# Rebalancing engine work in a fused attention and MoE kernel: query/key high parts, the FFN's closing layer norm, gate timing, and the order of the maxima DMAs

A Trainium2 kernel in raw Bass, reviewed for correctness before it was run.

## The reference

~~~python
import numpy as np
import jax
import jax.numpy as jnp
def _softmax(x, axis=-1):
    return jax.nn.softmax(x, axis=axis)
def _gelu(x):
    return jax.nn.gelu(x, approximate=True)
def _silu(x):
    return jax.nn.silu(x)
def _sigmoid(x):
    return jax.nn.sigmoid(x)
def _layernorm(x, axis=-1, eps=1e-05):
    m = jnp.mean(x, axis=axis, keepdims=True)
    v = jnp.var(x, axis=axis, keepdims=True)
    return (x - m) / jnp.sqrt(v + eps)
def _scatter_add(tgt, idx, src, axis=0):
    return tgt.at[idx].add(src)
def _segment_sum(src, seg, n):
    return jax.ops.segment_sum(src, seg, n)
kernel_name = 'mk_sandwich_d1_jaxref_r8_c62636'
def setup_inputs(seed: int=0):
    np.random.seed(seed)
    _w = jnp.asarray
    def _L0_attn_setup():
        import jax, jax.numpy as jnp
        import numpy as np
        EMBED_DIM = 128
        NUM_HEADS = 16
        HEAD_DIM = EMBED_DIM // NUM_HEADS
        SEQ_LEN = 128
        BATCH = 4
        MAX_REL_POS = 2
        def _rel_index(length_q, length_k):
            q = jnp.arange(length_q)[:, None]
            k = jnp.arange(length_k)[None, :]
            return jnp.clip(k - q, -MAX_REL_POS, MAX_REL_POS) + MAX_REL_POS
        key = jax.random.key(seed)
        ks = jax.random.split(key, 12)
        s = 1.0 / np.sqrt(EMBED_DIM)
        x = jax.random.normal(ks[0], (BATCH, SEQ_LEN, EMBED_DIM), dtype=jnp.float32)
        W_q = jax.random.normal(ks[1], (EMBED_DIM, EMBED_DIM), dtype=jnp.float32) * s
        b_q = jnp.zeros((EMBED_DIM,), dtype=jnp.float32)
        W_k = jax.random.normal(ks[2], (EMBED_DIM, EMBED_DIM), dtype=jnp.float32) * s
        b_k = jnp.zeros((EMBED_DIM,), dtype=jnp.float32)
        W_v = jax.random.normal(ks[3], (EMBED_DIM, EMBED_DIM), dtype=jnp.float32) * s
        b_v = jnp.zeros((EMBED_DIM,), dtype=jnp.float32)
        W_o = jax.random.normal(ks[4], (EMBED_DIM, EMBED_DIM), dtype=jnp.float32) * s
        b_o = jnp.zeros((EMBED_DIM,), dtype=jnp.float32)
        lim = float(np.sqrt(6.0 / (2 * MAX_REL_POS + 1 + HEAD_DIM)))
        rel_k_table = jax.random.uniform(ks[5], (2 * MAX_REL_POS + 1, HEAD_DIM), jnp.float32, -lim, lim)
        rel_v_table = jax.random.uniform(ks[6], (2 * MAX_REL_POS + 1, HEAD_DIM), jnp.float32, -lim, lim)
        return {'x': x, 'W_q': W_q, 'b_q': b_q, 'W_k': W_k, 'b_k': b_k, 'W_v': W_v, 'b_v': b_v, 'W_o': W_o, 'b_o': b_o, 'rel_k_table': rel_k_table, 'rel_v_table': rel_v_table}
    _L0_attn_in = _L0_attn_setup()
    def _L0_ffn_setup():
        import jax, jax.numpy as jnp
        import numpy as np
        D_MODEL = 128
        H_SHARED = 256
        H_ROUTED = 128
        N_EXPERTS = 8
        TOP_K = 2
        key = jax.random.key(seed)
        ks = jax.random.split(key, 8)
        B, T = (2, 256)
        sc_d = 1.0 / np.sqrt(D_MODEL)
        sc_hs = 1.0 / np.sqrt(H_SHARED)
        sc_hr = 1.0 / np.sqrt(H_ROUTED)
        return {'x': jax.random.normal(ks[0], (B, T, D_MODEL), dtype=jnp.float32), 'router_w': jax.random.normal(ks[1], (N_EXPERTS, D_MODEL), dtype=jnp.float32) * sc_d, 'router_bias': jnp.zeros((N_EXPERTS,), dtype=jnp.float32), 'sw1': jax.random.normal(ks[2], (D_MODEL, H_SHARED), dtype=jnp.float32) * sc_d, 'sw3': jax.random.normal(ks[3], (D_MODEL, H_SHARED), dtype=jnp.float32) * sc_d, 'sw2': jax.random.normal(ks[4], (H_SHARED, D_MODEL), dtype=jnp.float32) * sc_hs, 'ew1': jax.random.normal(ks[5], (N_EXPERTS, D_MODEL, H_ROUTED), dtype=jnp.float32) * sc_d, 'ew2': jax.random.normal(ks[6], (N_EXPERTS, H_ROUTED, D_MODEL), dtype=jnp.float32) * sc_hr}
    _L0_ffn_in = _L0_ffn_setup()
    _d = {'L0_attn_x': _L0_attn_in['x'], 'L0_attn_W_q': _L0_attn_in['W_q'], 'L0_attn_b_q': _L0_attn_in['b_q'], 'L0_attn_W_k': _L0_attn_in['W_k'], 'L0_attn_b_k': _L0_attn_in['b_k'], 'L0_attn_W_v': _L0_attn_in['W_v'], 'L0_attn_b_v': _L0_attn_in['b_v'], 'L0_attn_W_o': _L0_attn_in['W_o'], 'L0_attn_b_o': _L0_attn_in['b_o'], 'L0_attn_rel_k_table': _L0_attn_in['rel_k_table'], 'L0_attn_rel_v_table': _L0_attn_in['rel_v_table'], 'L0_ffn_router_w': _L0_ffn_in['router_w'], 'L0_ffn_router_bias': _L0_ffn_in['router_bias'], 'L0_ffn_sw1': _L0_ffn_in['sw1'], 'L0_ffn_sw3': _L0_ffn_in['sw3'], 'L0_ffn_sw2': _L0_ffn_in['sw2'], 'L0_ffn_ew1': _L0_ffn_in['ew1'], 'L0_ffn_ew2': _L0_ffn_in['ew2']}
    _x0 = _d['L0_attn_x']
    _d['L0_attn_x'] = jax.random.normal(jax.random.fold_in(jax.random.key(seed), 1), (16, 512, 128), dtype=_x0.dtype)
    del _x0
    return _d
def reference(L0_attn_x, L0_attn_W_q, L0_attn_b_q, L0_attn_W_k, L0_attn_b_k, L0_attn_W_v, L0_attn_b_v, L0_attn_W_o, L0_attn_b_o, L0_attn_rel_k_table, L0_attn_rel_v_table, L0_ffn_router_w, L0_ffn_router_bias, L0_ffn_sw1, L0_ffn_sw3, L0_ffn_sw2, L0_ffn_ew1, L0_ffn_ew2):
    def _L0_attn_ref(x, W_q, b_q, W_k, b_k, W_v, b_v, W_o, b_o, rel_k_table, rel_v_table):
        import jax, jax.numpy as jnp
        import numpy as np
        EMBED_DIM = 128
        NUM_HEADS = 16
        HEAD_DIM = EMBED_DIM // NUM_HEADS
        SEQ_LEN = 128
        BATCH = 4
        MAX_REL_POS = 2
        def _rel_index(length_q, length_k):
            q = jnp.arange(length_q)[:, None]
            k = jnp.arange(length_k)[None, :]
            return jnp.clip(k - q, -MAX_REL_POS, MAX_REL_POS) + MAX_REL_POS
        B, S, E = x.shape
        H, D = (NUM_HEADS, HEAD_DIM)
        scale = jnp.sqrt(jnp.asarray(D, x.dtype))
        Q = x @ W_q + b_q
        K = x @ W_k + b_k
        V = x @ W_v + b_v
        Qh = Q.reshape(B, S, H, D).transpose(0, 2, 1, 3)
        Kh = K.reshape(B, S, H, D).transpose(0, 2, 1, 3)
        Vh = V.reshape(B, S, H, D).transpose(0, 2, 1, 3)
        scores = jnp.einsum('bhqd,bhkd->bhqk', Qh, Kh)
        idx = _rel_index(S, S)
        rel_k = rel_k_table[idx]
        scores = (scores + jnp.einsum('bhqd,qkd->bhqk', Qh, rel_k)) / scale
        causal = jnp.tril(jnp.ones((S, S), dtype=bool))
        scores = jnp.where(causal[None, None], scores, jnp.asarray(-1000000000.0, scores.dtype))
        attn = jax.nn.softmax(scores, axis=-1)
        out = jnp.einsum('bhqk,bhkd->bhqd', attn, Vh)
        rel_v = rel_v_table[idx]
        out = out + jnp.einsum('bhqk,qkd->bhqd', attn, rel_v)
        out = out.transpose(0, 2, 1, 3).reshape(B, S, E)
        return out @ W_o + b_o
    def _L0_ffn_ref(x, router_w, router_bias, sw1, sw3, sw2, ew1, ew2):
        import jax, jax.numpy as jnp
        import numpy as np
        D_MODEL = 128
        H_SHARED = 256
        H_ROUTED = 128
        N_EXPERTS = 8
        TOP_K = 2
        B, T, C = x.shape
        xf = x.reshape(-1, C)
        shared_out = jax.nn.silu(xf @ sw1) * (xf @ sw3) @ sw2
        s = jax.nn.sigmoid((xf @ router_w.T).astype(jnp.float32))
        sel_scores = s + router_bias.astype(jnp.float32)
        _, topk_idx = jax.lax.top_k(sel_scores, TOP_K)
        s_sel = jnp.take_along_axis(s, topk_idx, axis=1)
        denom = s_sel.sum(axis=1, keepdims=True)
        gates = jnp.where(denom > 1e-09, s_sel / (denom + 1e-09), 1.0 / TOP_K).astype(x.dtype)
        one_hot = jax.nn.one_hot(topk_idx, N_EXPERTS, dtype=x.dtype)
        comb = jnp.einsum('nke,nk->ne', one_hot, gates)
        h = jax.nn.gelu(jnp.einsum('nd,edh->neh', xf, ew1), approximate=False)
        y = jnp.einsum('neh,ehd->ned', h, ew2)
        routed_out = jnp.einsum('ned,ne->nd', y, comb)
        return (shared_out + routed_out).reshape(B, T, C)
    x = L0_attn_x
    x = x + _layernorm(_L0_attn_ref(_layernorm(x, axis=-1), L0_attn_W_q, L0_attn_b_q, L0_attn_W_k, L0_attn_b_k, L0_attn_W_v, L0_attn_b_v, L0_attn_W_o, L0_attn_b_o, L0_attn_rel_k_table, L0_attn_rel_v_table), axis=-1)
    x = x + _layernorm(_L0_ffn_ref(_layernorm(x, axis=-1), L0_ffn_router_w, L0_ffn_router_bias, L0_ffn_sw1, L0_ffn_sw3, L0_ffn_sw2, L0_ffn_ew1, L0_ffn_ew2), axis=-1)
    return x
_drawn_inputs = setup_inputs
def setup_inputs(seed=0):
    import zlib
    import numpy as np
    out = dict(_drawn_inputs(seed))
    spreads = {'L0_attn_b_q': (0.0, 0.1),
     'L0_attn_b_k': (0.0, 0.1),
     'L0_attn_b_v': (0.0, 0.1),
     'L0_attn_b_o': (0.0, 0.1),
     'L0_ffn_router_bias': (0.0, 0.1)}
    factors = {}
    for name, (base, spread) in spreads.items():
        noise = np.random.default_rng([zlib.crc32(name.encode()), seed]).standard_normal(out[name].shape)
        drawn = base * np.exp(spread * noise) if base else spread * noise
        out[name] = jnp.asarray(drawn.astype(out[name].dtype))
    for name, factor in factors.items():
        out[name] = (out[name] * factor).astype(out[name].dtype)
    return out
~~~

## The kernel before

This version passed the check below.

Parts that the change does not touch are left out, as marked.

~~~python
from contextlib import ExitStack
import numpy as np
import concourse.bass as bass
from concourse import mybir
F32 = mybir.dt.float32
F16 = mybir.dt.float16
BF16 = mybir.dt.bfloat16
U32 = mybir.dt.uint32
F32R = mybir.dt.float32r
ALU = mybir.AluOpType
ACT = mybir.ActivationFunctionType
AX = mybir.AxisListType
P = 128
NSEQ, SEQ = 16, 512
NT = SEQ // P
H, D = 16, 8
NPAIR, NGRP = H // 2, H // 4
SCALE = float(D) ** -0.5
EPS = 1e-5
M_UNIT = 16.0
MASKED = -1e30
TERMS = 4
STACK = TERMS * D
M_ROW = P - 2
PBUF = 4
NE, HR, HS = 8, 128, 256
NC = HS // P
DIAG = P + 1
WIDTH = [SEQ - P * kt for kt in range(NT)]
START = [sum(WIDTH[:kt]) for kt in range(NT)]
PCOLS = sum(WIDTH)
SLOTS = NPAIR * NT * 2
AT = {"av2": 2, "e_sums": 6, "m1": 10, "s_tok": 14, "av3": 18, "v": 20, "xT": 24, "oT": 28, "oproj": 32,
      "qk": 36, "av0": 38, "m0": 42, "av1": 52, "xn2": 57, "logits": 61}
STAGE = {"av2": "C", "e_sums": "A", "m1": "B", "s_tok": "A", "av3": "C", "v": "A", "oT": "C", "xT": "F",
         "oproj": "C", "qk": "F", "av0": "B", "m0": "A", "av1": "B", "xn2": "C", "logits": "C"}
STAGE.update({f"s{i}": "A" for i in range(NPAIR * NT)})
WIDE_ORDER = [what for _, what in sorted([(AT[w], w) for w in ("v", "oT", "xT", "oproj", "qk")]
                                         + [(2 * i + 1.5, f"s{i}") for i in range(NPAIR * NT)])]
MISC_ORDER = sorted((w for w in AT if w not in WIDE_ORDER), key=AT.get)
LOOP0, LOOP_STEPS = 3, NSEQ - 4 - (NSEQ - 4) % 2
CHAIN_DVE, CHAIN_POOL = 37, 14
class Step:
    def __init__(self, t0, u=None):
        self.t0, self.u = t0, u
        self.F, self.A, self.B, self.C = self._on(t0).values()
        self.f, self.a, self.b, self.c = t0, t0 - 1, t0 - 2, t0 - 3
    @staticmethod
    def _on(t):
        return {stage: 0 <= t - lag < NSEQ for lag, stage in enumerate("FABC")}
    def seq(self, s0):
        return s0 if self.u is None else self.u * 2 + s0
    def at(self, count, rate):
        return count if self.u is None else self.u * (2 * rate) + count
    def _uses(self, order, what):
        before = sum(self._on(t)[STAGE[w]] for t in range(self.t0) for w in order)
        return before + sum(self._on(self.t0)[STAGE[w]] for w in order[:order.index(what)])
    def misc(self, what):
        return self.at(self._uses(MISC_ORDER, what), len(MISC_ORDER))
    def wide(self, what):
        n = self._uses(WIDE_ORDER, what)
        return self.at(n, len(WIDE_ORDER)), n % 2
    def wide_before(self, what):
        n = self._uses(WIDE_ORDER, what) // 2
        return n if self.u is None else self.u * len(WIDE_ORDER) + n
# ... lines 66 to 73 left out
class Ffn:
    def __init__(self, s0, u=None):
        self.s0, self.u = s0, u
    def seq(self, s0):
        return s0 if self.u is None else self.u * 2 + s0
    def at(self, extra, rate):
        n = rate * self.s0 + extra
        return n if self.u is None else self.u * (2 * rate) + n
def ffn_steps(eng, body):
    body(Ffn(0))
    body(Ffn(1))
    with eng.Fori(0, (NSEQ - 4) // 2) as u:
        body(Ffn(2, u))
        body(Ffn(3, u))
    body(Ffn(NSEQ - 2))
    body(Ffn(NSEQ - 1))
UNITS = [("c", 0), ("e", 0), ("e", 1), ("e", 2), ("c", 1)] + [("e", e) for e in range(3, NE)]
CHAIN_FFN = 41
LAG = 2
EXPERT_POS = [UNITS.index(("e", e)) for e in range(NE)]
def hid(f, i):
    return (f.s0 * len(UNITS) + i) % 4
class Own:
    def __init__(self, eng, sem, per_step):
        self.eng, self.sem, self.per_step, self.n, self.base = eng, sem, per_step, 0, None
    def begin(self, st):
        if st.t0 == LOOP0:
# ... lines 101 to 114 left out
    def end(self):
        if LOOP0 <= self.st.t0 < NSEQ and self.per_step != self.n - self.first:
            raise AssertionError((self.n - self.first, self.per_step))
    def mark(self, ins):
        ins.then_inc(self.sem, 1)
        self.n += 1
    def settle(self, apart=None):
        self.eng.wait_ge(self.sem, self.st.at(self.n, self.per_step))
        if apart is not None:
            self.eng.sem_inc(apart, 1)
def need(eng, sem, value):
    if not isinstance(value, int) or value > 0:
        eng.wait_ge(sem, value)
# ... lines 128 to 130 left out
def block_kernel(nc, x, W_q, b_q, W_k, b_k, W_v, b_v, W_o, b_o, rel_k, rel_v,
                 router_w, router_bias, sw1, sw3, sw2, ew1, ew2, out):
    ctx = ExitStack()
    with ctx:
        def sb(name, shape, dt=F32):
            return ctx.enter_context(nc.sbuf_tensor(name, shape, dt))
        def sem(name):
            return ctx.enter_context(nc.semaphore(name))
# ... lines 139 to 170 left out
        xnT_dram = nc.dram_tensor("xnT_dram", [NSEQ, P, SEQ], F32, kind="Internal").ap()
# ... lines 172 to 238 left out
        with ExitStack() as attention:
            def sb_attention(name, shape, dt=F32):
                return attention.enter_context(nc.sbuf_tensor(name, shape, dt))
# ... lines 242 to 257 left out
        fT = sb("fT", [P, SEQ])
        f_tok = sb("f_tok", [P, SEQ])
        result = sb("result", [P, SEQ])
        ps_exp = [ctx.enter_context(nc.psum_tensor(f"ps_exp{i}", [P, SEQ], F32)) for i in range(2)]
        ps_wide = [ctx.enter_context(nc.psum_tensor(f"ps_wide{i}", [P, 2, SEQ], F32)) for i in range(2)]
        ps_av = ctx.enter_context(nc.psum_tensor("ps_av", [P, SEQ], F32))
        ps_misc = ctx.enter_context(nc.psum_tensor("ps_misc", [P, SEQ], F32))
        names = """attn_loaded const_made const_ready x_loaded0 x_loaded1 x_loaded2 dve_own pool_own wide_full wide_free0 wide_free1
            misc_full misc_free stats1 xn_ready qk_ready qk_split e_ready
            stacks00 stacks01 stacks10 stacks11 v_ready near_ready k_zeros v_rows bias_full bias_ready k_rows q_rows m16_ready mrow0 mrow1 d_ready p_ready
            exp_full exp_done p_masked av_full av_copied o_ready stats2
            x1_ready stats3 xn2_ready xnT_stored
            ffn_loaded ffn_const attn_over xe_loaded0 xe_loaded1 xe_split w_split chosen_ready gateT_full gateT_ready front_full
            uv_full tanh_ready act_ready hidden_ready uv_free gates_full second_done fT_ready f_tok_full f_tok_ready
            passed_sp passed_pool passed_dve passed_pe stats4 rstd4 z4_ready out_ready stored dve_own2 pool_own2""".split()
        S = {n: sem(n) for n in names}
        x_loaded = [S["x_loaded0"], S["x_loaded1"], S["x_loaded2"]]
        stacks = [[S[f"stacks{par}{half}"] for half in range(2)] for par in range(2)]
        mrow = [S["mrow0"], S["mrow1"]]
        wide_free = [S["wide_free0"], S["wide_free1"]]
        N_ATTN_LOADS = 4 + 1 + 8 + 1 + 5
        N_CONST_MADE, N_POOL_CONST, N_CONST = 10, 7, 7 + 10
        x_v = x.rearrange("b (i p) d -> p b i d", p=P)
        out_v = out.rearrange("b (i p) d -> p b i d", p=P)
# ... lines 282 to 286 left out
        def _(sp):
# ... lines 288 to 306 left out
            def stacks_out(st, s, half):
# ... lines 308 to 311 left out
                for stks, parts in (((qs[par], qs[par]), (qh, qh, ql, ql)), (ks[par], (kh, kl, kh, kl))):
                    for b, stk in enumerate(stks):
                        for r, part in enumerate(parts):
                            lo = 64 * b + D * r
                            src = 64 * b + 32 * half
                            sp.dma_start(stk[lo:lo + D, prs, :], part[src:src + 32, :]).then_inc(stacks[par][half], 16)
            def maxima_out(st, s, half):
                wait_apart(sp, S["misc_free"], st.misc(f"m{half}") + 1, passed["sp"])
                for b in range(2):
# ... lines 321 to 323 left out
            def step(st):
# ... lines 325 to 327 left out
                if st.A:
                    need(sp, S["exp_full"], st.at(SLOTS * (st.a - 1), SLOTS))
                    stacks_out(st, st.a, 1)
                if st.B:
                    maxima_out(st, st.b, 1)
                if st.t0 == NSEQ + 1:
                    sp.wait_ge(S["exp_full"], SLOTS * (NSEQ - 1))
                    for dst, src in ((w_first[:, 0:2, :], sw1.rearrange("d (c h) -> d c h", c=NC)),
                                     (w_first[:, 2:4, :], sw3.rearrange("d (c h) -> d c h", c=NC)),
                                     (w_first[:, 4:, :], ew1.rearrange("e d h -> d e h")),
                                     (sw2_s[:, :, :], sw2.rearrange("(c p) d -> p c d", p=P)),
                                     (ew2_s[:, :, :], ew2.rearrange("e h d -> h e d"))):
                        sp.dma_start(dst, src).then_inc(S["ffn_loaded"], 16)
                if st.F:
                    wait_apart(sp, S["qk_split"], st.at(2 * (st.f + 1), 2), passed["sp"])
                    need(sp, S["exp_full"], st.at(SLOTS * (st.f - 2) + SLOTS // 2, SLOTS))
                    stacks_out(st, st.f, 0)
                if st.A:
                    maxima_out(st, st.a, 0)
                if st.t0 == NSEQ + 2:
                    sp.wait_ge(S["av_full"], NGRP * NSEQ)
                    sp.wait_ge(S["xnT_stored"], 16 * (NSEQ - 1))
                    load_xe(0, 0)
                    load_xe(1, 1)
                if st.C:
                    wait_apart(sp, S["misc_free"], st.misc("xn2") + 1, passed["sp"])
                    sp.dma_start(xnT_dram[st.seq(st.c)], xn2T[:, :]).then_inc(S["xnT_stored"], 16)
            steps(sp, step)
            def ffn(f):
                if f.s0 + 2 < NSEQ:
                    wait_apart(sp, S["front_full"], f.at(NE + NC, NE + NC), passed["sp"])
                    load_xe(f.seq(f.s0 + 2), f.s0 % 2)
                wait_apart(sp, S["out_ready"], f.at(1, 1), passed["sp"])
                sp.dma_start(out_v[:, f.seq(f.s0)], result[:, :].rearrange("p (i d) -> p i d", i=NT)).then_inc(S["stored"], 16)
            sp.wait_ge(S["xnT_stored"], 16 * NSEQ)
            ffn_steps(sp, ffn)
            sp.wait_ge(S["stored"], 16 * NSEQ)
        @block.gpsimd
        def _(pool):
# ... lines 367 to 403 left out
            def normalise(st, seq, dst, src, mv, var, rs, got):
# ... lines 405 to 410 left out
                return pool.tensor_tensor(dst, dst, rs[:, :].unsqueeze(2).to_broadcast([P, NT, P]), ALU.mult)
            def tiles(v):
                return v.rearrange("p (t c) -> p t c", t=NT)
            def mask_pair(st, pr):
# ... lines 415 to 421 left out
            def near_half(st, s, half):
                pool.wait_ge(S["p_ready"], st.at(2 * s + half + 1, 2))
                if half == 0:
                    pool.wait_ge(wide_free[st.wide("v")[1]], st.wide_before("v") + 1)
                    need(pool, S["o_ready"], st.at(NGRP * (s - 1), NGRP))
                hs = slice(half * 8, half * 8 + 8)
# ... lines 428 to 438 left out
            def step(st):
# ... lines 440 to 461 left out
                if st.C:
                    normalise(st, st.c, xn2[:, :, :], tiles(xr[:, st.seq(st.c), :]), mv3, var3, rs3,
                              "stats3").then_inc(S["xn2_ready"], 1)
                if st.A:
                    near_half(st, st.a, 0)
                if st.B:
                    mask_pair(st, 6)
                    mask_pair(st, 7)
                own.end()
            steps(pool, step)
            own2 = Own(pool, S["pool_own2"], 1)
            def end_of(f, seq, st0):
                wait_apart(pool, S["stats4"], f.at(st0 + 1, 1), passed["pool"])
                own2.mark(pool.tensor_scalar(var2[:, :], mv2[:, :, 1], 1.0, EPS, ALU.mult, ALU.add))
                own2.settle()
                pool.tensor_tensor(rs2[:, :], var2[:, :], neg_half[:, :], ALU.pow).then_inc(S["rstd4"], 1)
                pool.wait_ge(S["z4_ready"], f.at(st0 + 1, 1))
                need(pool, S["stored"], f.at(16 * st0, 16))
                pool.tensor_tensor(result[:, :], xr[:, seq, :], z[:, :, :].rearrange("p i d -> p (i d)"),
                                   ALU.add).then_inc(S["out_ready"], 1)
            def ffn(f):
                own2.begin_ffn(f)
                if f.s0 > 0:
                    end_of(f, f.seq(f.s0 - 1), -1)
                own2.end_ffn(f)
            ffn_steps(pool, ffn)
            end_of(Ffn(NSEQ - 1), NSEQ - 1, 0)
        @block.scalar
        def _(act):
# ... lines 491 to 496 left out
            def exp_unit(st, pr, n):
# ... lines 498 to 500 left out
                if n == 0 and pr % 2 == 0:
                    need(act, S["av_full"], st.at(NGRP * st.b + pr // 2 - 1, NGRP))
                w = WIDTH[kt]
                act.activation(prob[pr % PBUF][:, b, START[kt]:START[kt] + w], ps_exp[b][:, 0:w], ACT.Exp,
                               scale=SCALE).then_inc(S["exp_done"], 1)
            def xT_out(st):
                n, unit = st.wide("xT")
                act.wait_ge(S["wide_full"], n + 1)
                act.copy(xnT[:, 1:1 + SEQ], ps_wide[unit][:, 0, :]).then_inc(wide_free[unit], 1)
            def qk_out(st):
                n, unit = st.wide("qk")
                act.wait_ge(S["wide_full"], n + 1)
                if st.t0 == 0:
                    act.wait_ge(S["const_ready"], N_CONST)
                if st.f > 0:
                    for half in range(2):
                        act.wait_ge(stacks[(st.f - 1) % 2][half], st.at(256 * ((st.f - 1) // 2 + 1), 128))
                    act.wait_ge(S["e_ready"], st.at(2 * st.f, 2))
                act.activation(qf[:, :], ps_wide[unit][:, 0, :], ACT.Identity, bias=bq[:, :]).then_inc(S["qk_ready"], 1)
                act.activation(kf[:, :], ps_wide[unit][:, 1, :], ACT.Identity, bias=bk[:, :]).then_inc(wide_free[unit], 1)
            def high_part(st, hi, f):
                if hi is qh:
                    act.wait_ge(S["qk_ready"], st.at(3 * st.f + 1, 3))
                else:
                    act.wait_ge(wide_free[st.wide("qk")[1]], st.wide_before("qk") + 1)
                act.copy(hi[:, :], f[:, :]).then_inc(S["qk_ready"], 1)
            def v_out(st):
                n, unit = st.wide("v")
                act.wait_ge(S["wide_full"], n + 1)
                need(act, S["av_full"], st.at(NGRP * (st.a - 1), NGRP))
                if st.u is None and st.a < 2:
                    act.wait_ge(S["v_rows"], 2 * st.a + 2)
                act.copy(vp[st.a % 2][:, :, :, 0:D].rearrange("p t h d -> p (t h) d"),
                         ps_wide[unit][:, 0, :].rearrange("p (c d) -> p c d", d=D)).then_inc(S["v_ready"], 1)
            def oT_out(st):
                n, unit = st.wide("oT")
                act.wait_ge(S["wide_full"], n + 1)
                need(act, S["xnT_stored"], st.at(16 * st.c, 16))
                act.copy(oT[:, :], ps_wide[unit][:, 0, :]).then_inc(wide_free[unit], 1)
            def s_rows_out(st):
                act.wait_ge(S["misc_full"], st.misc("e_sums") + 1)
                act.copy(s_rows[:, :], ps_misc[0:64, :]).then_inc(S["misc_free"], 1)
            def av_out(st, s, g):
                act.wait_ge(S["av_full"], st.at(NGRP * s + g + 1, NGRP))
                act.copy(av_s[g % 2][:, :], ps_av[:, :]).then_inc(S["av_copied"], 1)
            def xn2T_out(st):
                act.wait_ge(S["misc_full"], st.misc("xn2") + 1)
                act.copy(xn2T[:, :], ps_misc[:, :]).then_inc(S["misc_free"], 1)
            def logits_out(st):
                act.wait_ge(S["misc_full"], st.misc("logits") + 1)
                act.activation(logit[:, st.seq(st.c), :], ps_misc[:, 0:NT * NE], ACT.Exp,
                               scale=-1.0).then_inc(S["misc_free"], 1)
            def mT_out(st, s, half):
                act.wait_ge(S["misc_full"], st.misc(f"m{half}") + 1)
                if s > 0:
                    act.wait_ge(mrow[half], st.at(32 * s, 32))
                act.copy(mT[half][:, :], ps_misc[:, :].bitcast(F16)[0:H // 2, 0:SEQ]).then_inc(S["misc_free"], 1)
            def p_near_exp(st, s, half):
                act.wait_ge(S["d_ready"], st.at(2 * s + half + 1, 2))
# ... lines 560 to 565 left out
            def step(st):
                def exps(pr, units=range(2 * NT)):
                    if st.B:
                        for n in units:
# ... lines 570 to 583 left out
                if st.A:
                    v_out(st)
                exps(2, range(5, 2 * NT))
                exps(3, range(1))
                if st.F:
                    xT_out(st)
                exps(3, range(1, 5))
                if st.C:
                    oT_out(st)
                exps(3, range(5, 2 * NT))
                if st.B:
                    av_out(st, st.b, 0)
                exps(4, range(5))
                if st.F:
                    qk_out(st)
                exps(4, range(5, 6))
                if st.F:
                    high_part(st, qh, qf)
                exps(4, range(6, 7))
                if st.F:
                    high_part(st, kh, kf)
                exps(4, range(7, 2 * NT))
                if st.t0 == 0:
                    key_rows(1)
                exps(5, range(3))
                if st.A:
                    mT_out(st, st.a, 0)
                    p_near_exp(st, st.a, 0)
                exps(5, range(3, 2 * NT))
                if st.B:
                    av_out(st, st.b, 1)
                exps(6)
                exps(7, range(2))
                if st.C:
                    xn2T_out(st)
                exps(7, range(2, 6))
                if st.C:
                    logits_out(st)
                exps(7, range(6, 2 * NT))
                if st.B:
                    av_out(st, st.b, 2)
            steps(act, step)
            def gateT_out(f, ahead):
                act.wait_ge(S["gateT_full"], f.at(ahead + 1, 1))
                act.copy(gateT[:, :], ps_misc[:, :].bitcast(BF16)[0:64, 0:SEQ]).then_inc(S["gateT_ready"], 1)
            def end_out(f, s):
                act.wait_ge(S["second_done"], f.at(len(UNITS) * (s + 1), len(UNITS)))
                act.copy(fT[:, :], ps_av[:, :]).then_inc(S["fT_ready"], 1)
            def ffn(f):
                if f.s0 == 0:
                    act.wait_ge(S["av_full"], NGRP * NSEQ)
                    gateT_out(f, 0)
                for i, (kind, k) in enumerate(UNITS):
                    if kind == "c":
                        act.wait_ge(S["front_full"], f.at(i + 1, len(UNITS)))
                        before = UNITS.index(("c", 1 - k)) + 1 - (0 if k else len(UNITS))
                        need(act, S["hidden_ready"], f.at(before, len(UNITS)))
                        act.activation(tanh_u[:, :], ps_wide[1][:, 0, :], ACT.Tanh, scale=0.5).then_inc(S["act_ready"], 1)
                    else:
                        act.wait_ge(S["front_full"], f.at(i + 1, len(UNITS)))
                        before = EXPERT_POS[k - 2] + 1 if k >= 2 else EXPERT_POS[k - 2] + 1 - len(UNITS)
                        need(act, S["hidden_ready"], f.at(before, len(UNITS)))
                        act.activation(act_out[k % 2][:, :], ps_exp[k % 2][:, :], ACT.Gelu).then_inc(S["act_ready"], 1)
                    if i == 1 and f.s0 > 0:
                        end_out(f, -1)
                if f.s0 < NSEQ - 1:
                    gateT_out(f, 1)
            ffn_steps(act, ffn)
            end_out(Ffn(NSEQ - 1), 0)
        @block.vector
        def _(dve):
            own = Own(dve, S["dve_own"], CHAIN_DVE)
            def ready(ins):
                ins.then_inc(S["const_ready"], 1)
            def buffers(i):
                for b in range(2):
                    dve.memset(ks[i][b][:, :, :].bitcast(F32), 0.0).then_inc(S["k_zeros"], 1)
                dve.memset(qs[i][:, :, :].bitcast(F32), 0.0).then_inc(S["q_rows"], 1)
                dve.memset(vp[i][:, :, :, :], 0.0).then_inc(S["v_rows"], 1)
# ... lines 663 to 693 left out
            def bn(src, st_):
                for i in range(NT):
                    own.mark(dve.bn_stats(st_[:, i, :], src[:, i * P:i * P + P]))
            def aggregate(st_, mv, done):
                own.settle(passed["dve"])
                for i in range(NT):
                    last = dve.bn_aggr(mv[:, i, :], st_[:, i, :])
                    if i < NT - 1:
                        own.mark(last)
                last.then_inc(S[done], 1)
            def ln1_bn(st):
                dve.wait_ge(x_loaded[min(st.t0, 2)], 16)
                need(dve, S["xn_ready"], st.at(st.f, 1))
                bn(xr[:, st.seq(st.f), :], st1)
            def near_products(st):
                dve.wait_ge(S["qk_ready"], st.at(3 * (st.f + 1), 3))
                dve.wait_ge(wide_free[st.wide("qk")[1]], st.wide_before("qk") + 1)
                dve.scalar_tensor_tensor(e0[:, :], kf[:, :], dk[:, 1:2], qf[:, :], ALU.add,
                                         ALU.mult).then_inc(S["e_ready"], 1)
                dve.scalar_tensor_tensor(e1[:, 1:SEQ], kf[:, 0:SEQ - 1], dk[:, 0:1], qf[:, 1:SEQ], ALU.add,
                                         ALU.mult).then_inc(S["e_ready"], 1)
            def split(st):
                dve.wait_ge(S["qk_ready"], st.at(3 * (st.f + 1), 3))
                dve.wait_ge(wide_free[st.wide("qk")[1]], st.wide_before("qk") + 1)
                if st.f > 0:
                    for half in range(2):
                        dve.wait_ge(stacks[(st.f - 1) % 2][half], st.at(256 * ((st.f - 1) // 2 + 1), 128))
                dve.tensor_tensor(ql[:, :], qf[:, :], qh[:, :], ALU.subtract).then_inc(S["qk_split"], 1)
                dve.tensor_tensor(kl[:, :], kf[:, :], kh[:, :], ALU.subtract).then_inc(S["qk_split"], 1)
            def values_out(st):
                n, unit = st.wide("v")
                dve.wait_ge(S["wide_full"], n + 1)
                need(dve, S["near_ready"], st.at(4 * st.a, 4))
                for i in (1, 0):
                    if i == 0:
                        dve.wait_ge(S["v_ready"], st.at(st.a + 1, 1))
                    last = dve.tensor_tensor(v_near[:, i], ps_wide[unit][:, i, :].rearrange("p (t c) -> p t c", t=NT),
                                             dv[:, 1 - i, :].unsqueeze(1).to_broadcast([P, NT, P]), ALU.add)
                    if i == 1:
                        own.mark(last)
                last.then_inc(wide_free[unit], 1)
            def s_max(st, i):
                pr, qt = i // NT, i % NT
                n, unit = st.wide(f"s{i}")
                dve.wait_ge(S["wide_full"], n + 1)
                dve.tensor_reduce(mx[:, qt, 2 * pr:2 * pr + 2], ps_wide[unit][:, :, 0:P * (qt + 1)], AX.X,
                                  ALU.max).then_inc(wide_free[unit], 1)
            def s_tok_out(st):
                dve.wait_ge(S["misc_full"], st.misc("s_tok") + 1)
# ... lines 743 to 749 left out
            def max_half(st, s, half):
                hs = slice(half * 8, half * 8 + 8)
                then = st if half == 0 else Step(st.t0 - 1, st.u)
                for i in (1, 2):
                    what = f"s{NPAIR * NT // 2 * (half + 1) - i}"
                    dve.wait_ge(wide_free[then.wide(what)[1]], then.wide_before(what) + 1)
                own.mark(dve.tensor_tensor(mxa[:, :, hs], mx[:, :, hs], s_tok[:, 0, :, hs], ALU.max))
                own.settle()
                own.mark(dve.tensor_tensor(mx[:, :, hs], mxa[:, :, hs], s_tok[:, 1, :, hs], ALU.max))
                own.settle()
                need(dve, S["p_ready"], st.at(2 * (s - 1) + half + 1, 2))
                dve.tensor_scalar(m16[:, :, hs], mx[:, :, hs], 1.0 / M_UNIT, None, ALU.mult).then_inc(S["m16_ready"], 1)
                dve.wait_ge(S["m16_ready"], st.at(2 * s + half + 1, 2))
                for k in range(2):
# ... lines 764 to 768 left out
            def av_tok_out(st, s, g):
# ... lines 770 to 785 left out
                dve.tensor_tensor(o_tok[:, :, cols].rearrange("p t (j d) -> p t j d", d=D), num[:, :, :, :],
                                  rden[:, :, :].unsqueeze(3).to_broadcast([P, NT, 4, D]),
                                  ALU.mult).then_inc(S["o_ready"], 1)
            def y_out(st):
                n, unit = st.wide("oproj")
                dve.wait_ge(S["wide_full"], n + 1)
                dve.tensor_tensor(y[:, :, :], ps_wide[unit][:, 0, :].rearrange("p (t c) -> p t c", t=NT),
                                  bo[:, :].unsqueeze(1).to_broadcast([P, NT, P]), ALU.add).then_inc(wide_free[unit], 1)
            def y_bn(st):
                _, unit = st.wide("oproj")
                dve.wait_ge(wide_free[unit], st.wide_before("oproj") + 1)
                bn(y[:, :, :].rearrange("p t c -> p (t c)"), st2)
            def x1_bn(st):
# ... lines 799 to 832 left out
            def gates_out(f, ahead):
# ... lines 834 to 845 left out
                dve.tensor_tensor(gate3[:, :, 2 * NE:3 * NE], gate_r[:, :, :], gate3[:, :, NE:2 * NE],
                                  ALU.subtract).then_inc(S["chosen_ready"], 1)
            def first_gates():
                dve.wait_ge(S["misc_free"], Step(3).misc("logits") + 1)
# ... lines 850 to 853 left out
            def step(st):
                own.begin(st)
                def maxima(lo, hi):
                    if st.A:
                        for i in range(lo, hi):
# ... lines 859 to 907 left out
                maxima(25, 27)
                if st.B:
                    av_tok_out(st, st.b, 1)
                maxima(27, 32)
                if st.t0 == NSEQ + 1:
                    first_gates()
                own.end()
            steps(dve, step)
            def end_stats(f, s):
                dve.wait_ge(S["f_tok_full"], f.at(s + 1, 1))
                need(dve, S["z4_ready"], f.at(s, 1))
                dve.tensor_copy(f_tok[:, :], ps_misc[:, :]).then_inc(S["f_tok_ready"], 1)
                dve.wait_ge(S["f_tok_ready"], f.at(s + 1, 1))
                for i in range(NT):
                    own2.mark(dve.bn_stats(st2[:, i, :], f_tok[:, i * P:i * P + P]))
                own2.settle(passed["dve"])
                for i in range(NT):
                    last = dve.bn_aggr(mv2[:, i, :], st2[:, i, :])
                    if i < NT - 1:
                        own2.mark(last)
                last.then_inc(S["stats4"], 1)
            def end_z(f, s):
                dve.wait_ge(S["rstd4"], f.at(s + 1, 1))
                need(dve, S["out_ready"], f.at(s, 1))
                for i in range(NT):
                    last = dve.tensor_scalar(z[:, i, :], f_tok[:, i * P:i * P + P], mv2[:, i, 0:1], rs2[:, i:i + 1],
                                             ALU.subtract, ALU.mult)
                    if i < NT - 1:
                        own2.mark(last)
                last.then_inc(S["z4_ready"], 1)
            def split_rows(f, ahead):
                par = (f.s0 + ahead) % 2
                n = f.s0 + ahead
                dve.wait_ge([S["xe_loaded0"], S["xe_loaded1"]][par],
                            16 * (n // 2 + 1) if f.u is None else f.u * 16 + 16 * (n // 2 + 1))
                need(dve, S["front_full"], f.at(len(UNITS) * (ahead - 1), len(UNITS)))
                do(dve.tensor_copy(xe_high[par][:, :].bitcast(F32R), xeT[par][:, :]))
                dve.tensor_tensor(xe_low[par][:, :].bitcast(F32R), xeT[par][:, :], xe_high[par][:, :], ALU.subtract).then_inc(S["xe_split"], 1)
            def split_weights():
                dve.wait_ge(S["ffn_loaded"], 16 * 5)
                do(dve.tensor_copy(w_high[:, :, :].bitcast(F32R), w_first[:, :, :]))
                dve.tensor_tensor(w_low[:, :, :].bitcast(F32R), w_first[:, :, :], w_high[:, :, :], ALU.subtract).then_inc(S["w_split"], 1)
            def back_needed(f, i, kind):
                need(dve, S["second_done"], f.at(i - 3, len(UNITS)))
            def ffn(f):
                own2.begin_ffn(f)
                if f.s0 == 0:
                    dve.wait_ge(S["av_full"], NGRP * NSEQ)
                for i, (kind, k) in enumerate(UNITS):
                    dve.wait_ge(S["act_ready"], f.at(i + 1, len(UNITS)))
                    back_needed(f, i, kind)
                    if kind == "c":
                        need(dve, S["hidden_ready"], f.at(i, len(UNITS)))
                        do(dve.scalar_tensor_tensor(silu2[:, :], tanh_u[:, :], 1.0, ps_wide[1][:, 0, :], ALU.add, ALU.mult))
                        dve.scalar_tensor_tensor(hidden[hid(f, i)][:, :], silu2[:, :], 0.5, ps_wide[1][:, 1, :], ALU.mult,
                                                 ALU.mult).then_inc(S["hidden_ready"], 1)
                    else:
                        dve.tensor_tensor(hidden[hid(f, i)][:, :], act_out[k % 2][:, :], ps_wide[0][:, k % 2, :],
                                          ALU.mult).then_inc(S["hidden_ready"], 1)
                    if i == 1 and f.s0 < NSEQ - 1:
                        gates_top(f, 1)
                    if i == 3 and f.s0 > 0:
                        end_stats(f, -1)
                    if i == 4 and f.s0 < NSEQ - 1:
                        gates_chosen(f, 1)
                    if i == 5 and f.s0 < NSEQ - 1:
                        gates_out(f, 1)
                    if i == 6 and f.s0 > 0:
                        end_z(f, -1)
                    if i == 7 and f.s0 < NSEQ - 1:
                        split_rows(f, 1)
                own2.end_ffn(f)
            split_weights()
            split_rows(Ffn(0), 0)
            dve.wait_ge(S["misc_free"], Step(NSEQ + 2).misc("logits") + 1)
            ffn_steps(dve, ffn)
            end_stats(Ffn(NSEQ - 1), 0)
            end_z(Ffn(NSEQ - 1), 0)
        @block.tensor
        def _(pe):
            def wide(st, what):
                _, unit = st.wide(what)
                need(pe, wide_free[unit], st.wide_before(what))
                return ps_wide[unit]
            def misc(st, what):
                need(pe, S["misc_free"], st.misc(what))
                return ps_misc
            def exp_unit(st, pr, n):
                i = 2 * NT * pr + n
                kt, b = n // 2, n % 2
                par = st.b % 2
                need(pe, S["exp_done"], st.at(2 * NPAIR * NT * st.b + i - 1, 2 * NPAIR * NT))
                if n == 0 and pr % 4 == 0:
                    pe.wait_ge(mrow[pr // 4], st.at(32 * (st.b + 1), 32))
# ... lines 1002 to 1004 left out
            def s_unit(st, i):
                pr, qt = i // NT, i % NT
                par = st.a % 2
                if qt == 0 and pr % 4 == 0:
                    pe.wait_ge(stacks[par][pr // 4], st.at(256 * (st.a // 2 + 1), 128))
                if i == 0 and st.a < 2:
                    pe.wait_ge(S["k_rows"], 2 * st.a + 2)
# ... lines 1012 to 1042 left out
            def x_transpose(st):
                u = wide(st, "xT")
                pe.wait_ge(S["xn_ready"], st.at(st.f + 1, 1))
                transposes(lambda i: u[:, 0, i * P:i * P + P], lambda i: xn[:, i, :], ident[:, :], S["wide_full"])
            def qk(st):
                u = wide(st, "qk")
                pe.wait_ge(wide_free[st.wide("xT")[1]], st.wide_before("xT") + 1)
                pe.matmul(u[:, 0, :], wq[:, :], xnT[:, 1:1 + SEQ], start=True, stop=True)
                pe.matmul(u[:, 1, :], wk[:, :], xnT[:, 1:1 + SEQ], start=True, stop=True).then_inc(S["wide_full"], 1)
# ... lines 1052 to 1062 left out
            def o_proj(st):
                u = wide(st, "oproj")
                pe.wait_ge(wide_free[st.wide("oT")[1]], st.wide_before("oT") + 1)
                for i in range(NT):
                    last = pe.matmul(u[:, 0, i * P:i * P + P], oT[:, i * P:i * P + P], wo[:, :], start=True, stop=True)
# ... lines 1068 to 1165 left out
            def end_transpose(f, s):
                pe.wait_ge(S["fT_ready"], f.at(s + 1, 1))
                pe.wait_ge(S["gateT_ready"], f.at(min(s + 2, 1), 1))
                for i in range(NT):
                    last = pe.transpose(ps_misc[:, i * P:i * P + P], fT[:, i * P:i * P + P], ident[:, :])
                last.then_inc(S["f_tok_full"], 1)
            def ffn(f):
                n = len(UNITS)
# ... lines 1174 to 1190 left out
_INS = ["L0_attn_x", "L0_attn_W_q", "L0_attn_b_q", "L0_attn_W_k", "L0_attn_b_k", "L0_attn_W_v", "L0_attn_b_v",
        "L0_attn_W_o", "L0_attn_b_o", "L0_attn_rel_k_table", "L0_attn_rel_v_table", "L0_ffn_router_w",
        "L0_ffn_router_bias", "L0_ffn_sw1", "L0_ffn_sw3", "L0_ffn_sw2", "L0_ffn_ew1", "L0_ffn_ew2"]
def kernel(**inputs):
# ... lines 1195 to 1198 left out
    for name in _INS:
        a = np.ascontiguousarray(inputs[name])
        arrays[name] = a
        args.append(nc.dram_tensor(name, a.shape, mybir.dt.from_np(a.dtype), kind="ExternalInput").ap())
    args.append(nc.dram_tensor("out", (NSEQ, SEQ, P), F32, kind="ExternalOutput").ap())
# ... lines 1204 to 1207 left out
~~~

## The change

The change takes work off the Scalar and Vector engines where they limit the pipeline. The high parts of q and k are now rounded on the Vector engine inside `split`, so the Scalar engine no longer waits for the stack DMAs before it overwrites `qf` and `kf`. In the FFN tail the Scalar engine evacuates the transposed output to `f_tok`, and the Pool engine does the whole normalisation instead of handing `rs2` back to the Vector engine. Gate work is moved to other expert slots, and the half-0 maxima DMA is issued before the next sequence's stacks.

~~~diff
--- before.py
+++ after.py
@@ -38,9 +38,9 @@
 WIDE_ORDER = [what for _, what in sorted([(AT[w], w) for w in ("v", "oT", "xT", "oproj", "qk")]
                                          + [(2 * i + 1.5, f"s{i}") for i in range(NPAIR * NT)])]
 MISC_ORDER = sorted((w for w in AT if w not in WIDE_ORDER), key=AT.get)
 LOOP0, LOOP_STEPS = 3, NSEQ - 4 - (NSEQ - 4) % 2
-CHAIN_DVE, CHAIN_POOL = 37, 14
+CHAIN_DVE, CHAIN_POOL = 39, 14
 class Step:
     def __init__(self, t0, u=None):
         self.t0, self.u = t0, u
         self.F, self.A, self.B, self.C = self._on(t0).values()
@@ -87,9 +87,9 @@
         body(Ffn(3, u))
     body(Ffn(NSEQ - 2))
     body(Ffn(NSEQ - 1))
 UNITS = [("c", 0), ("e", 0), ("e", 1), ("e", 2), ("c", 1)] + [("e", e) for e in range(3, NE)]
-CHAIN_FFN = 41
+CHAIN_FFN = 38
 LAG = 2
 EXPERT_POS = [UNITS.index(("e", e)) for e in range(NE)]
 def hid(f, i):
     return (f.s0 * len(UNITS) + i) % 4
@@ -268,9 +268,9 @@
             exp_full exp_done p_masked av_full av_copied o_ready stats2
             x1_ready stats3 xn2_ready xnT_stored
             ffn_loaded ffn_const attn_over xe_loaded0 xe_loaded1 xe_split w_split chosen_ready gateT_full gateT_ready front_full
             uv_full tanh_ready act_ready hidden_ready uv_free gates_full second_done fT_ready f_tok_full f_tok_ready
-            passed_sp passed_pool passed_dve passed_pe stats4 rstd4 z4_ready out_ready stored dve_own2 pool_own2""".split()
+            passed_sp passed_pool passed_dve passed_pe stats4 z4_ready out_ready stored dve_own2 pool_own2""".split()
         S = {n: sem(n) for n in names}
         x_loaded = [S["x_loaded0"], S["x_loaded1"], S["x_loaded2"]]
         stacks = [[S[f"stacks{par}{half}"] for half in range(2)] for par in range(2)]
         mrow = [S["mrow0"], S["mrow1"]]
@@ -337,14 +337,14 @@
                                      (w_first[:, 4:, :], ew1.rearrange("e d h -> d e h")),
                                      (sw2_s[:, :, :], sw2.rearrange("(c p) d -> p c d", p=P)),
                                      (ew2_s[:, :, :], ew2.rearrange("e h d -> h e d"))):
                         sp.dma_start(dst, src).then_inc(S["ffn_loaded"], 16)
+                if st.A:
+                    maxima_out(st, st.a, 0)
                 if st.F:
                     wait_apart(sp, S["qk_split"], st.at(2 * (st.f + 1), 2), passed["sp"])
                     need(sp, S["exp_full"], st.at(SLOTS * (st.f - 2) + SLOTS // 2, SLOTS))
                     stacks_out(st, st.f, 0)
-                if st.A:
-                    maxima_out(st, st.a, 0)
                 if st.t0 == NSEQ + 2:
                     sp.wait_ge(S["av_full"], NGRP * NSEQ)
                     sp.wait_ge(S["xnT_stored"], 16 * (NSEQ - 1))
                     load_xe(0, 0)
@@ -468,14 +468,19 @@
                     mask_pair(st, 6)
                     mask_pair(st, 7)
                 own.end()
             steps(pool, step)
-            own2 = Own(pool, S["pool_own2"], 1)
+            own2 = Own(pool, S["pool_own2"], 3)
             def end_of(f, seq, st0):
                 wait_apart(pool, S["stats4"], f.at(st0 + 1, 1), passed["pool"])
                 own2.mark(pool.tensor_scalar(var2[:, :], mv2[:, :, 1], 1.0, EPS, ALU.mult, ALU.add))
+                own2.mark(pool.tensor_tensor(z[:, :, :], tiles(f_tok[:, :]), mv2[:, :, 0:1].to_broadcast([P, NT, P]),
+                                             ALU.subtract))
                 own2.settle()
-                pool.tensor_tensor(rs2[:, :], var2[:, :], neg_half[:, :], ALU.pow).then_inc(S["rstd4"], 1)
+                own2.mark(pool.tensor_tensor(rs2[:, :], var2[:, :], neg_half[:, :], ALU.pow))
+                own2.settle()
+                pool.tensor_tensor(z[:, :, :], z[:, :, :], rs2[:, :].unsqueeze(2).to_broadcast([P, NT, P]),
+                                   ALU.mult).then_inc(S["z4_ready"], 1)
                 pool.wait_ge(S["z4_ready"], f.at(st0 + 1, 1))
                 need(pool, S["stored"], f.at(16 * st0, 16))
                 pool.tensor_tensor(result[:, :], xr[:, seq, :], z[:, :, :].rearrange("p i d -> p (i d)"),
                                    ALU.add).then_inc(S["out_ready"], 1)
@@ -512,19 +517,12 @@
                 act.wait_ge(S["wide_full"], n + 1)
                 if st.t0 == 0:
                     act.wait_ge(S["const_ready"], N_CONST)
                 if st.f > 0:
-                    for half in range(2):
-                        act.wait_ge(stacks[(st.f - 1) % 2][half], st.at(256 * ((st.f - 1) // 2 + 1), 128))
                     act.wait_ge(S["e_ready"], st.at(2 * st.f, 2))
+                    act.wait_ge(S["qk_split"], st.at(2 * st.f, 2))
                 act.activation(qf[:, :], ps_wide[unit][:, 0, :], ACT.Identity, bias=bq[:, :]).then_inc(S["qk_ready"], 1)
                 act.activation(kf[:, :], ps_wide[unit][:, 1, :], ACT.Identity, bias=bk[:, :]).then_inc(wide_free[unit], 1)
-            def high_part(st, hi, f):
-                if hi is qh:
-                    act.wait_ge(S["qk_ready"], st.at(3 * st.f + 1, 3))
-                else:
-                    act.wait_ge(wide_free[st.wide("qk")[1]], st.wide_before("qk") + 1)
-                act.copy(hi[:, :], f[:, :]).then_inc(S["qk_ready"], 1)
             def v_out(st):
                 n, unit = st.wide("v")
                 act.wait_ge(S["wide_full"], n + 1)
                 need(act, S["av_full"], st.at(NGRP * (st.a - 1), NGRP))
@@ -595,15 +593,9 @@
                     av_out(st, st.b, 0)
                 exps(4, range(5))
                 if st.F:
                     qk_out(st)
-                exps(4, range(5, 6))
-                if st.F:
-                    high_part(st, qh, qf)
-                exps(4, range(6, 7))
-                if st.F:
-                    high_part(st, kh, kf)
-                exps(4, range(7, 2 * NT))
+                exps(4, range(5, 2 * NT))
                 if st.t0 == 0:
                     key_rows(1)
                 exps(5, range(3))
                 if st.A:
@@ -628,8 +620,12 @@
                 act.copy(gateT[:, :], ps_misc[:, :].bitcast(BF16)[0:64, 0:SEQ]).then_inc(S["gateT_ready"], 1)
             def end_out(f, s):
                 act.wait_ge(S["second_done"], f.at(len(UNITS) * (s + 1), len(UNITS)))
                 act.copy(fT[:, :], ps_av[:, :]).then_inc(S["fT_ready"], 1)
+            def f_tok_out(f, s):
+                act.wait_ge(S["f_tok_full"], f.at(s + 1, 1))
+                need(act, S["z4_ready"], f.at(s, 1))
+                act.copy(f_tok[:, :], ps_misc[:, :]).then_inc(S["f_tok_ready"], 1)
             def ffn(f):
                 if f.s0 == 0:
                     act.wait_ge(S["av_full"], NGRP * NSEQ)
                     gateT_out(f, 0)
@@ -645,12 +641,15 @@
                         need(act, S["hidden_ready"], f.at(before, len(UNITS)))
                         act.activation(act_out[k % 2][:, :], ps_exp[k % 2][:, :], ACT.Gelu).then_inc(S["act_ready"], 1)
                     if i == 1 and f.s0 > 0:
                         end_out(f, -1)
+                    if i == 2 and f.s0 > 0:
+                        f_tok_out(f, -1)
                 if f.s0 < NSEQ - 1:
                     gateT_out(f, 1)
             ffn_steps(act, ffn)
             end_out(Ffn(NSEQ - 1), 0)
+            f_tok_out(Ffn(NSEQ - 1), 0)
         @block.vector
         def _(dve):
             own = Own(dve, S["dve_own"], CHAIN_DVE)
             def ready(ins):
@@ -705,20 +704,23 @@
                 dve.wait_ge(x_loaded[min(st.t0, 2)], 16)
                 need(dve, S["xn_ready"], st.at(st.f, 1))
                 bn(xr[:, st.seq(st.f), :], st1)
             def near_products(st):
-                dve.wait_ge(S["qk_ready"], st.at(3 * (st.f + 1), 3))
+                dve.wait_ge(S["qk_ready"], st.at(st.f + 1, 1))
                 dve.wait_ge(wide_free[st.wide("qk")[1]], st.wide_before("qk") + 1)
                 dve.scalar_tensor_tensor(e0[:, :], kf[:, :], dk[:, 1:2], qf[:, :], ALU.add,
                                          ALU.mult).then_inc(S["e_ready"], 1)
                 dve.scalar_tensor_tensor(e1[:, 1:SEQ], kf[:, 0:SEQ - 1], dk[:, 0:1], qf[:, 1:SEQ], ALU.add,
                                          ALU.mult).then_inc(S["e_ready"], 1)
             def split(st):
-                dve.wait_ge(S["qk_ready"], st.at(3 * (st.f + 1), 3))
+                dve.wait_ge(S["qk_ready"], st.at(st.f + 1, 1))
                 dve.wait_ge(wide_free[st.wide("qk")[1]], st.wide_before("qk") + 1)
                 if st.f > 0:
                     for half in range(2):
                         dve.wait_ge(stacks[(st.f - 1) % 2][half], st.at(256 * ((st.f - 1) // 2 + 1), 128))
+                own.mark(dve.tensor_copy(qh[:, :], qf[:, :]))
+                own.mark(dve.tensor_copy(kh[:, :], kf[:, :]))
+                own.settle()
                 dve.tensor_tensor(ql[:, :], qf[:, :], qh[:, :], ALU.subtract).then_inc(S["qk_split"], 1)
                 dve.tensor_tensor(kl[:, :], kf[:, :], kh[:, :], ALU.subtract).then_inc(S["qk_split"], 1)
             def values_out(st):
                 n, unit = st.wide("v")
@@ -913,11 +915,9 @@
                     first_gates()
                 own.end()
             steps(dve, step)
             def end_stats(f, s):
-                dve.wait_ge(S["f_tok_full"], f.at(s + 1, 1))
                 need(dve, S["z4_ready"], f.at(s, 1))
-                dve.tensor_copy(f_tok[:, :], ps_misc[:, :]).then_inc(S["f_tok_ready"], 1)
                 dve.wait_ge(S["f_tok_ready"], f.at(s + 1, 1))
                 for i in range(NT):
                     own2.mark(dve.bn_stats(st2[:, i, :], f_tok[:, i * P:i * P + P]))
                 own2.settle(passed["dve"])
@@ -925,17 +925,8 @@
                     last = dve.bn_aggr(mv2[:, i, :], st2[:, i, :])
                     if i < NT - 1:
                         own2.mark(last)
                 last.then_inc(S["stats4"], 1)
-            def end_z(f, s):
-                dve.wait_ge(S["rstd4"], f.at(s + 1, 1))
-                need(dve, S["out_ready"], f.at(s, 1))
-                for i in range(NT):
-                    last = dve.tensor_scalar(z[:, i, :], f_tok[:, i * P:i * P + P], mv2[:, i, 0:1], rs2[:, i:i + 1],
-                                             ALU.subtract, ALU.mult)
-                    if i < NT - 1:
-                        own2.mark(last)
-                last.then_inc(S["z4_ready"], 1)
             def split_rows(f, ahead):
                 par = (f.s0 + ahead) % 2
                 n = f.s0 + ahead
                 dve.wait_ge([S["xe_loaded0"], S["xe_loaded1"]][par],
@@ -963,27 +954,24 @@
                                                  ALU.mult).then_inc(S["hidden_ready"], 1)
                     else:
                         dve.tensor_tensor(hidden[hid(f, i)][:, :], act_out[k % 2][:, :], ps_wide[0][:, k % 2, :],
                                           ALU.mult).then_inc(S["hidden_ready"], 1)
-                    if i == 1 and f.s0 < NSEQ - 1:
+                    if i == 0 and f.s0 < NSEQ - 1:
                         gates_top(f, 1)
                     if i == 3 and f.s0 > 0:
                         end_stats(f, -1)
-                    if i == 4 and f.s0 < NSEQ - 1:
+                    if i == 5 and f.s0 < NSEQ - 1:
                         gates_chosen(f, 1)
-                    if i == 5 and f.s0 < NSEQ - 1:
+                    if i == 6 and f.s0 < NSEQ - 1:
                         gates_out(f, 1)
-                    if i == 6 and f.s0 > 0:
-                        end_z(f, -1)
                     if i == 7 and f.s0 < NSEQ - 1:
                         split_rows(f, 1)
                 own2.end_ffn(f)
             split_weights()
             split_rows(Ffn(0), 0)
             dve.wait_ge(S["misc_free"], Step(NSEQ + 2).misc("logits") + 1)
             ffn_steps(dve, ffn)
             end_stats(Ffn(NSEQ - 1), 0)
-            end_z(Ffn(NSEQ - 1), 0)
         @block.tensor
         def _(pe):
             def wide(st, what):
                 _, unit = st.wide(what)
~~~

## The check

The check is the build for the chip, then a run in the instruction-level simulator with its race detector on. The run must end, and the outputs must be finite and agree with the reference within bounds. The ways it can end:

A. it passes
B. a data race: two accesses to the same memory (SBUF, PSUM or DRAM) that nothing orders, a PSUM bank conflict among them
C. a semaphore race: a wait that different increments can meet, or an increment or clear that is not ordered with a wait and can change what the wait sees
D. deadlock or hang: instructions wait on each other for ever, whether the build finds the cycle, the simulator stops, or the run times out
E. NaN or inf turns up in an output or on the way
F. wrong values: finite, but they differ from the reference by more than the check allows
G. a read of memory that was never written or still holds another tile's data, or an access out of bounds
H. the build refuses the kernel: no space, an operand or instruction that the hardware rules do not allow, or a check of the builder such as low-precision accumulation
I. the chip stops the program with an error

## The review, before the run

**q/k split.** `qf` and `kf` are read only by `near_products` and `split`. `qk_out` now waits for `e_ready` and `qk_split` at `2*st.f`, which covers both readers of the previous sequence.
- The writer of `qh` and `kh` is now DVE. `split` already waits on both halves of `stacks[(st.f - 1) % 2]` before writing, so the DMAs that read the old parts have landed.
- The copies are marked and `own.settle()` precedes the subtractions. SP's `qk_split` wait therefore covers qh, ql, kh and kl.
- `qk_ready` drops from three increments per step to one. Both visible waits became `st.at(st.f + 1, 1)`.
- `kf` is covered by the `wide_free` wait.

**Counts.**
- DVE gains two marks per step: 37 to 39.
- In the FFN, `end_z` loses three marks: 41 to 38. `f_tok`'s copy was never marked.
- Pool's `end_of` has three marks (var2, z, rs2), matching `Own(pool, S["pool_own2"], 3)`.
- `rstd4` has no user left.

**SP order.** `maxima_out(st, st.a, 0)` now precedes the `exp_full` wait for half 0. The reused qs rows stay protected, because the step opens with `need(sp, S["exp_full"], st.at(SLOTS * (st.a - 1), SLOTS))`, covering exps through sequence a-2. The m0 chain does not need the next sequence's stacks, so no cycle forms.

**f_tok.** ACT waits for `f_tok_full` at s+1 and `z4_ready` at s. The latter implies that Pool's subtract and DVE's `bn_stats` on the old contents are finished.
- The data reaches Pool by ACT `f_tok_ready`, DVE `stats4`, then Pool.
- PE's next writes to `ps_misc` stay ordered. DVE waits for `f_tok_ready` before the later `chosen_ready` and `hidden_ready` increments that PE consumes.
- The final call gives `f_tok_full` 16 and `z4_ready` 15, both reachable.

**Pool normalisation.** `mv2` is complete at `stats4`, and DVE rewrites it only after `z4_ready`. `var2` and `rs2` are settled before use. The multiply is waited on through `z4_ready` before `result` reads `z`. `mv2[:, :, 0:1]` and `rs2.unsqueeze(2)` broadcast to the shape of `z`.

**Least trusted place: reuse of `z`.** The old `end_z` had `need(dve, S["out_ready"], f.at(s, 1))`. Pool's new subtract into `z` has no such wait.
- For sequence q it follows the result add of q-1 in Pool program order only.
- `need(pool, S["stored"], ...)` comes after `z` is rewritten.
- The indirect route through SP's `xe` loads proves only results up to q-2.
- This is a write after a read on one in-order engine. Each Q7 core handles its own 16 partitions in both instructions, so no other core's data is involved. On the machine it is safe. It would fail only if the detector demands a semaphore for a same-engine write after read.

**Deadlock.** ACT now blocks after unit 2 until `f_tok_full`. PE must issue `end_transpose` before it needs hidden unit 3. The old DVE wait sat after unit 3, so the margin shrinks by one unit. PE's slot is in omitted code; with `LAG = 2`, any slot from i = 1 to i = 4 works.
- `gates_out` moves from unit 5 to unit 6. PE's gate transpose must therefore follow the front of unit 6, which is plausible because ACT takes `gateT` only at the end.
- `gates_top` at unit 0 is safe. `act_ready` for unit 0 follows ACT's `gateT_out`, so the old gate transpose is finished.

**Numerics.** The split residual is recomputed from the DVE-rounded high part. Subtract then multiply is the same formula as before. There are no new unwritten reads.

Chances: A 60%, B 23%, C 3%, D 8%, E 1%, F 2%, G 1%, H 2%, I 0%.

Forecast: A

## The result

The version failed with a data race.

~~~text
RaceCondition: Single-core race (core 0)
WRITE(y) without proper synchronization with prior op READ(y) which is Pool instruction #882, but this WRITE is only synchronized with Pool instructions through #881.
Prior Instruction I-1597 :  PL TensorTensor wait:S[z4_ready]>=1 out=[dt.float32@result_set:[[512, 128], [1, 512]]] in=[dt.float32@xr_set:[[8192, 128], [1, 512]], dt.float32@y_set:[[512, 128], [1, 512]]] op=AluOpType.add  update:S[out_ready]++1
Current Instruction I-1610 :  PL TensorTensor out=[dt.float32@y_set:[[512, 128], [1, 512]]] in=[dt.float32@f_tok_set:[[512, 128], [1, 512]], dt.float32@mv2_set:[[8, 128], [2, 4], [0, 128]]] op=AluOpType.subtract  update:S[pool_own2]++1
~~~

## The repair

A later version passed the same check. Against the failing version:

~~~diff
--- before.py
+++ after.py
@@ -465,18 +465,19 @@
                 if st.A:
                     near_half(st, st.a, 0)
                 if st.B:
                     mask_pair(st, 6)
                     mask_pair(st, 7)
                 own.end()
             steps(pool, step)
             own2 = Own(pool, S["pool_own2"], 3)
             def end_of(f, seq, st0):
+                need(pool, S["out_ready"], f.at(st0, 1))
                 wait_apart(pool, S["stats4"], f.at(st0 + 1, 1), passed["pool"])
                 own2.mark(pool.tensor_scalar(var2[:, :], mv2[:, :, 1], 1.0, EPS, ALU.mult, ALU.add))
                 own2.mark(pool.tensor_tensor(z[:, :, :], tiles(f_tok[:, :]), mv2[:, :, 0:1].to_broadcast([P, NT, P]),
                                              ALU.subtract))
                 own2.settle()
                 own2.mark(pool.tensor_tensor(rs2[:, :], var2[:, :], neg_half[:, :], ALU.pow))
                 own2.settle()
                 pool.tensor_tensor(z[:, :, :], z[:, :, :], rs2[:, :].unsqueeze(2).to_broadcast([P, NT, P]),
                                    ALU.mult).then_inc(S["z4_ready"], 1)
~~~

## Why

**The fault.** `end_of` on Pool gained a first write to `z`: `own2.mark(pool.tensor_tensor(z[:, :, :], tiles(f_tok[:, :]), mv2[:, :, 0:1].to_broadcast([P, NT, P]), ALU.subtract))`. The last instruction of the previous `end_of` call is `pool.tensor_tensor(result[:, :], xr[:, seq, :], z...)`, which reads `z` and increments `out_ready`. Nothing makes the new write wait for that read to complete.

The old `end_z` on the Vector engine had the wait: `need(dve, S["out_ready"], f.at(s, 1))`. The change removed `end_z`, and no equivalent went to Pool. The message calls the memory `y_set`; the declaration that ties `z` to it is left out above.

**Which trips.** With `st0 = -1`, the prior instruction's wait value is `f.at(0, 1)`.
- It equals 1 at `Ffn(1)`, so the prior read is the result add for sequence 0.
- The next `end_of` runs in `Ffn(2, u)` with u = 0, for sequence 1. Its subtract is the current instruction.

**Why "through #881".** Before that subtract, Pool waits for `stats4` at `f.at(0, 1)` = 2.
- The second `stats4` comes from DVE's `end_stats`, which had waited for `z4_ready` at `f.at(-1, 1)` = 1. ACT's `f_tok_out` waits for the same value.
- That increment comes from the multiply just before the result add, which fits #881. The chain therefore stops one instruction short of #882.
- The other visible path runs through `out_ready` on SP to `stored`. Pool waits for `stored` only after it has rewritten `z`, and at `Ffn(2)`, u = 0, the value is 16·2 − 16 = 16.
- SP's next `load_xe` after that `out_ready` is sequence 3, used in DVE's `split_rows` at unit 7 of `Ffn(2)`. That is after `end_stats` at unit 3.

The two Pool instructions are in program order, and the detector does not count that as ordering a write after a read. Each later call has the same gap; the tool shows the first.

**The repair.** The repair diff adds a single line, at the head of `end_of`: `need(pool, S["out_ready"], f.at(st0, 1))`.
- At `Ffn(1)` the value is 0, and `need` emits nothing.
- At `Ffn(2, u)` it is 2u + 1, and at the final call it is 15. Each is exactly the number of result adds issued by then.
- The awaited increment belongs to an earlier Pool instruction, so the wait adds no cycle.

`out_ready` is attached to the add itself, so the wait proves completion of the read. It supplies the missing order rather than hiding the access. It also restores the condition of the removed `end_z`, now on the engine that writes.

The q/k split, the gate timing, the maxima order and the move of `f_tok` to ACT are unchanged in the repair. That version passed, so they needed no correction for this check.

**Not settled.** The evidence does not show whether the write would ever overtake the read on silicon. It also does not show whether a wait placed directly before the subtract would do as well; that is not run.

## On a chip

Probably little harm. The GPSIMD Engine Reference of the Trainium skill says a core may start its share of the next Pool instruction while other cores are still working, but that each core serves its own 16 partitions; here both instructions cover all 128 partitions, so each core only rewrites what it read itself. The stale-data hazard stated there concerns reads of what a different core wrote; that a core's own reads always precede its later writes is inferred, and no chip run is shown.

## The review in hindsight

The review found the exact place. It named the dropped `need(dve, S["out_ready"], f.at(s, 1))`, observed that `stored` is awaited after `z` is rewritten, and saw that the indirect route proves only results up to q-2. It then chose A with 23% on B.

"This is a write after a read on one in-order engine" is true, and "It would fail only if the detector demands a semaphore for a same-engine write after read" names the condition that decided the run. The mistake was the weight given to that condition: the review argued from the machine and left the checker's rule untested, although the check includes a race detector.

The kernel's own code pointed to the answer. In the `c` units DVE executes `need(dve, S["hidden_ready"], f.at(i, len(UNITS)))` before it rewrites `silu2`. DVE is the engine that increments `hidden_ready` and also the only visible reader of `silu2`. That is a same-engine wait guarding a rewrite after a read. In the changed function itself, Pool waits for its own `z4_ready` and calls `own2.settle()` between dependent instructions, though those waits order a read after a write. In a kernel that guards same-engine reuse this way, an unguarded `z` should have been forecast as B.

## What to carry to other kernels

When work moves to another engine, list every wait the old code held before each buffer write and find its replacement, even if reader and writer now share an engine. This race detector did not accept program order between two Pool instructions as ordering a write after a read; a completion increment on the reader, awaited before the next write, did pass. When a semaphore chain looks sufficient, check which instruction on the reader's engine it starts from: here that was the multiply, one instruction before the read that mattered.
